# Query and key norm path of the next image: inverse norms computed after a transpose, with reordered schedule steps and PSUM bank assignment

A Trainium2 kernel in raw Bass, reviewed for correctness before it was run.

## The reference

~~~python
import numpy as np
import jax
import jax.numpy as jnp
def _softmax(x, axis=-1):
    return jax.nn.softmax(x, axis=axis)
def _gelu(x):
    return jax.nn.gelu(x, approximate=True)
def _silu(x):
    return jax.nn.silu(x)
def _sigmoid(x):
    return jax.nn.sigmoid(x)
def _layernorm(x, axis=-1, eps=1e-05):
    m = jnp.mean(x, axis=axis, keepdims=True)
    v = jnp.var(x, axis=axis, keepdims=True)
    return (x - m) / jnp.sqrt(v + eps)
def _scatter_add(tgt, idx, src, axis=0):
    return tgt.at[idx].add(src)
def _segment_sum(src, seg, n):
    return jax.ops.segment_sum(src, seg, n)
kernel_name = 'mk_vit_tower_d1_tok_img1024_r4_29ede4'
def setup_inputs(seed: int=0):
    np.random.seed(seed)
    _w = jnp.asarray
    def _rec_inputs():
        import jax
        import jax.numpy as jnp
        _rk = jax.random.key(seed)
        x = jax.random.uniform(jax.random.fold_in(_rk, 1), (32, 3, 256, 256), jnp.float32, 0.0, 1)
        return x
    x = _rec_inputs()
    def _L0_tok_setup():
        import jax, jax.numpy as jnp
        import numpy as np
        _GRAY_W = (0.2989, 0.587, 0.114)
        key = jax.random.key(seed)
        x = jax.random.uniform(key, (32, 3, 256, 256), dtype=jnp.float32)
        sx = jnp.array([[-3.0, 0.0, 3.0], [-10.0, 0.0, 10.0], [-3.0, 0.0, 3.0]], dtype=jnp.float32)
        scharr = jnp.stack([sx, sx.T])[:, None, :, :]
        return {'x': x, 'scharr': scharr}
    _L0_tok_all = _L0_tok_setup()
    _L0_tok_in = {k: v for k, v in _L0_tok_all.items() if k in ('scharr',)}
    del _L0_tok_all
    def _L0_attn_setup():
        import jax, jax.numpy as jnp
        import numpy as np
        B, N, DIM = (4, 256, 256)
        H, DH = (16, 64)
        NUM_MEM = 4
        TOPK = 64
        QK_SCALE = 10.0
        def l2norm(t, eps=1e-12):
            return t / jnp.clip(jnp.linalg.norm(t, axis=-1, keepdims=True), eps)
        key = jax.random.key(seed)
        ks = jax.random.split(key, 12)
        s = 0.02
        inp = {'x': jax.random.normal(ks[0], (B, N, DIM), dtype=jnp.float32), 'Wq': jax.random.normal(ks[1], (DIM, H * DH), dtype=jnp.float32) * s, 'Wk': jax.random.normal(ks[2], (DIM, H * DH), dtype=jnp.float32) * s, 'Wv': jax.random.normal(ks[3], (DIM, H * DH), dtype=jnp.float32) * s, 'W_pre_th': jax.random.normal(ks[4], (H, H), dtype=jnp.float32) * (1.0 / H) ** 0.5, 'W_post_th': jax.random.normal(ks[5], (H, H), dtype=jnp.float32) * (1.0 / H) ** 0.5, 'mem_k': jax.random.normal(ks[6], (H, NUM_MEM, DH), dtype=jnp.float32), 'mem_v': jax.random.normal(ks[7], (H, NUM_MEM, DH), dtype=jnp.float32), 'head_scale_params': jnp.ones((1, H, 1, 1), dtype=jnp.float32), 'Wg': jax.random.normal(ks[8], (DIM, H * DH), dtype=jnp.float32) * s, 'bg': jnp.ones((H * DH,), dtype=jnp.float32), 'Wo': jax.random.normal(ks[9], (H * DH, DIM), dtype=jnp.float32) * s}
        return inp
    _L0_attn_all = _L0_attn_setup()
    _L0_attn_in = {k: v for k, v in _L0_attn_all.items() if k in ('Wq', 'Wk', 'Wv', 'W_pre_th', 'W_post_th', 'mem_k', 'mem_v', 'head_scale_params', 'Wg', 'bg', 'Wo')}
    del _L0_attn_all
    def _L0_ffn_setup():
        import jax, jax.numpy as jnp
        import numpy as np
        B, S, D = (4, 512, 256)
        N_EXPERTS, EXPERT_SIZE = (16, 64)
        WIDTH = N_EXPERTS * EXPERT_SIZE
        key = jax.random.key(seed)
        k_x, k_w1, k_w2, k_g = jax.random.split(key, 4)
        x = jax.random.normal(k_x, (B, S, D), dtype=jnp.float32)
        w1 = jax.random.normal(k_w1, (D, WIDTH), dtype=jnp.float32) / np.sqrt(D).astype(np.float32)
        b1 = jnp.zeros((WIDTH,), dtype=jnp.float32)
        w2 = jax.random.normal(k_w2, (WIDTH, D), dtype=jnp.float32) / np.sqrt(WIDTH).astype(np.float32)
        b2 = jnp.zeros((D,), dtype=jnp.float32)
        return {'x': x, 'w1': w1, 'b1': b1, 'w2': w2, 'b2': b2}
    _L0_ffn_all = _L0_ffn_setup()
    _L0_ffn_in = {k: v for k, v in _L0_ffn_all.items() if k in ('w1', 'b1', 'w2', 'b2')}
    del _L0_ffn_all
    return {'x': x, 'L0_tok_scharr': _L0_tok_in['scharr'], 'L0_attn_Wq': _L0_attn_in['Wq'], 'L0_attn_Wk': _L0_attn_in['Wk'], 'L0_attn_Wv': _L0_attn_in['Wv'], 'L0_attn_W_pre_th': _L0_attn_in['W_pre_th'], 'L0_attn_W_post_th': _L0_attn_in['W_post_th'], 'L0_attn_mem_k': _L0_attn_in['mem_k'], 'L0_attn_mem_v': _L0_attn_in['mem_v'], 'L0_attn_head_scale_params': _L0_attn_in['head_scale_params'], 'L0_attn_Wg': _L0_attn_in['Wg'], 'L0_attn_bg': _L0_attn_in['bg'], 'L0_attn_Wo': _L0_attn_in['Wo'], 'L0_ffn_w1': _L0_ffn_in['w1'], 'L0_ffn_b1': _L0_ffn_in['b1'], 'L0_ffn_w2': _L0_ffn_in['w2'], 'L0_ffn_b2': _L0_ffn_in['b2']}
def reference(x, L0_tok_scharr, L0_attn_Wq, L0_attn_Wk, L0_attn_Wv, L0_attn_W_pre_th, L0_attn_W_post_th, L0_attn_mem_k, L0_attn_mem_v, L0_attn_head_scale_params, L0_attn_Wg, L0_attn_bg, L0_attn_Wo, L0_ffn_w1, L0_ffn_b1, L0_ffn_w2, L0_ffn_b2):
    import jax
    import jax.numpy as jnp
    def _L0_tok_ref(x, scharr):
        import jax, jax.numpy as jnp
        import numpy as np
        _GRAY_W = (0.2989, 0.587, 0.114)
        w = jnp.asarray(_GRAY_W, dtype=x.dtype)
        gray = jnp.einsum('bchw,c->bhw', x, w)[:, None]
        edges = jax.lax.conv_general_dilated(gray, scharr, window_strides=(1, 1), padding='SAME', dimension_numbers=('NCHW', 'OIHW', 'NCHW'))
        abs_edges = jnp.sqrt(jnp.square(edges))
        edge = abs_edges.sum(axis=1) / 2
        return edge
    def _L0_attn_ref(x, Wq, Wk, Wv, W_pre_th, W_post_th, mem_k, mem_v, head_scale_params, Wg, bg, Wo):
        import jax, jax.numpy as jnp
        import numpy as np
        B, N, DIM = (4, 256, 256)
        H, DH = (16, 64)
        NUM_MEM = 4
        TOPK = 64
        QK_SCALE = 10.0
        def l2norm(t, eps=1e-12):
            return t / jnp.clip(jnp.linalg.norm(t, axis=-1, keepdims=True), eps)
        b, n, _ = x.shape
        q = (x @ Wq).reshape(b, n, H, DH).transpose(0, 2, 1, 3)
        k = (x @ Wk).reshape(b, n, H, DH).transpose(0, 2, 1, 3)
        v = (x @ Wv).reshape(b, n, H, DH).transpose(0, 2, 1, 3)
        mk = jnp.broadcast_to(mem_k[None], (b, H, NUM_MEM, DH))
        mv = jnp.broadcast_to(mem_v[None], (b, H, NUM_MEM, DH))
        k = jnp.concatenate([mk, k], axis=2)
        v = jnp.concatenate([mv, v], axis=2)
        q = l2norm(q)
        k = l2norm(k)
        dots = jnp.einsum('bhid,bhjd->bhij', q, k) * QK_SCALE
        dots = jnp.einsum('hg,bgij->bhij', W_pre_th, dots)
        mask_value = -jnp.finfo(dots.dtype).max
        j = n + NUM_MEM
        col_pos = jnp.arange(j) - NUM_MEM
        causal = jnp.arange(n)[:, None] < col_pos[None, :]
        dots = jnp.where(causal[None, None], mask_value, dots)
        top = jax.lax.top_k(dots, TOPK)[0]
        vk = top[..., -1:]
        dots = jnp.where(dots < vk, mask_value, dots)
        attn = jax.nn.softmax(dots, axis=-1)
        attn = jnp.einsum('hg,bgij->bhij', W_post_th, attn)
        out = jnp.einsum('bhij,bhjd->bhid', attn, v)
        out = out * head_scale_params
        out = out.transpose(0, 2, 1, 3).reshape(b, n, H * DH)
        gates = x @ Wg + bg
        out = out * jax.nn.sigmoid(gates)
        return out @ Wo
    def _L0_ffn_ref(x, w1, b1, w2, b2):
        import jax, jax.numpy as jnp
        import numpy as np
        B, S, D = (4, 512, 256)
        N_EXPERTS, EXPERT_SIZE = (16, 64)
        WIDTH = N_EXPERTS * EXPERT_SIZE
        h = jax.nn.relu(jnp.einsum('bsd,dw->bsw', x, w1) + b1)
        return jnp.einsum('bsw,wd->bsd', h, w2) + b2
    h = _L0_tok_ref(x, L0_tok_scharr)
    h = h + _L0_attn_ref(_layernorm(h, axis=-1), L0_attn_Wq, L0_attn_Wk, L0_attn_Wv, L0_attn_W_pre_th, L0_attn_W_post_th, L0_attn_mem_k, L0_attn_mem_v, L0_attn_head_scale_params, L0_attn_Wg, L0_attn_bg, L0_attn_Wo)
    h = h + _L0_ffn_ref(_layernorm(h, axis=-1), L0_ffn_w1, L0_ffn_b1, L0_ffn_w2, L0_ffn_b2)
    return h
_drawn_inputs = setup_inputs
def setup_inputs(seed=0):
    import zlib
    import numpy as np
    out = dict(_drawn_inputs(seed))
    spreads = {'L0_attn_head_scale_params': (1.0, 0.6),
     'L0_attn_bg': (1.0, 0.6),
     'L0_ffn_b1': (0.0, 0.324),
     'L0_ffn_b2': (0.0, 0.1)}
    factors = {'L0_attn_Wk': 3.85, 'L0_attn_W_pre_th': 2.764, 'L0_attn_mem_k': 3.49, 'L0_attn_Wg': 8.0}
    for name, (base, spread) in spreads.items():
        noise = np.random.default_rng([zlib.crc32(name.encode()), seed]).standard_normal(out[name].shape)
        drawn = base * np.exp(spread * noise) if base else spread * noise
        out[name] = jnp.asarray(drawn.astype(out[name].dtype))
    for name, factor in factors.items():
        out[name] = (out[name] * factor).astype(out[name].dtype)
    return out
~~~

## The kernel before

This version passed the check below.

Parts that the change does not touch are left out, as marked.

~~~python
from contextlib import ExitStack
import concourse.bass as bass
from concourse import mybir
F32 = mybir.dt.float32
ALU = mybir.AluOpType
ACT = mybir.ActivationFunctionType
P = 128
GRAY = (0.2989, 0.587, 0.114)
LN_EPS = 1e-5
NORM_EPS = 1e-12
QK_SCALE = 10.0
TOPK = 64
MASKED = -1e30
TAKEN = -3e38
SCHEDULE = {
    0: (("next", "load_x"), ("cur", "v")),
    1: (("prev", "project"), ("next", "gray")),
    2: (("next", "halo"), ("prev", "norm2"), ("cur", "keep_h"), ("cur", "gate")),
    3: (("prev", "xn2_t"), ("next", "edges")),
    4: (("next", "norm1"),),
    5: (("next", "xn_t"), ("next", "q")),
    6: (("next", "k"),),
    7: (("next", "sum_q"), ("prev", "ffn_up")),
    8: (("next", "sum_k"),),
    9: (("next", "scale_k"),),
    10: (("prev", "ffn_down"),),
    12: (("next", "dots1"),),
    13: (("next", "dots0"),),
    15: (("cur", "values"),),
}
class Tally:
    def __init__(self, eng):
        self.eng, self.seen = eng, {}
    def __call__(self, sem, events=1):
        self.seen[sem.name] = (sem, self.seen.get(sem.name, (sem, 0))[1] + events)
        return self.seen[sem.name][1]
    def peek(self, sem, events=1):
        return self.seen.get(sem.name, (sem, 0))[1] + events
    def settle(self):
        for sem, events in self.seen.values():
            self.eng.sem_inc(sem, -events)
        self.seen = {}
def vit_layer(nc, x, scharr, Wq, Wk, Wv, W_pre, W_post, mem_k, mem_v, head_scale, Wg, bg, Wo, w1, b1, w2, b2, out):
    B, C, N, D = x.shape
    H, MEM, DH = mem_k.shape
    HD = H * DH
    KT = D // P
    TT = N // P
    FT = HD // P
    WF = w1.shape[1] // P
    J = MEM + N
    R = P // H
    NB = N // R
    NP = NB // 2
    J0 = MEM + P
    I1 = P - R
    REST = J - 2 * P
# ... lines 58 to 60 left out
    ORDER = [p for n in range(NP // 2) for p in (NP - 1 - n, n)]
# ... lines 62 to 68 left out
    with ExitStack() as ctx:
        def sb(name, shape):
            return ctx.enter_context(nc.sbuf_tensor(name, shape, F32))
        def sem(name):
            return ctx.enter_context(nc.semaphore(name))
# ... lines 74 to 106 left out
        by_row = sb("by_row", [P, 2, 2, J])
        scores = sb("scores", [P, 4, 2, J])
        probs = sb("probs", [P, 2, 2, J])
        work = sb("work", [P, 2, J])
        mix_n = sb("mix_n", [P, 2, 2, P])
        pt0 = sb("pt0", [P, H, N])
        pt1 = sb("pt1", [P, H, N - I1])
        heads_t = sb("heads_t", [P, FT, N])
        stats = sb("stats", [P, TT, 6])
        mv = sb("mv", [P, TT, 2])
        rstd = sb("rstd", [P, TT])
        shift = sb("shift", [P, TT])
        qscale = sb("qscale", [P, TT, 4, 4])
        top8 = sb("top8", [P, 2, 8])
        cut8 = sb("cut8", [P, 2, 8])
        neg_max = sb("neg_max", [P, 2, 2])
        total = sb("total", [P, 2, 2])
        inv_total = sb("inv_total", [P, 2, 2])
        halo = edge_hi[32:35, 0:TT * D].rearrange("p (t d) -> p t d", t=TT)
        halo_w = edge_lo[32:35]
        abs_v = wide[:, 0:2, :]
        def q_scale(t, h):
            f = h // 2
            r = 2 * (f // 4) + h % 2
            return qscale[:, t, f % 4, r:r + 1]
        v_rest = edge_hi[0:REST, :]
        pt_rest = edge_lo[0:REST].rearrange("p a b c -> p (a b c)")[:, 0:H * R].rearrange("p (h r) -> p h r", h=H)
        banks = [ctx.enter_context(nc.psum_tensor(f"bank{i}", [P, 512], F32)) for i in range(4)]
        score_ps = [ctx.enter_context(nc.psum_tensor(f"score_ps{i}", [P, 512], F32)) for i in range(2)]
        pt_ps = [ctx.enter_context(nc.psum_tensor(f"pt_ps{i}", [P, 512], F32)) for i in range(2)]
        loaded_pool = sem("loaded_pool")
        loaded_pe = sem("loaded_pe")
        zeroed = sem("zeroed")
        gray_halo = sem("gray_halo")
        const_pe = sem("const_pe")
        const_act = sem("const_act")
        const_dve = sem("const_dve")
        pool_step = sem("pool_step")
        act_step = sem("act_step")
        dve_step = sem("dve_step")
        block_step = [sem(f"block_step{k}") for k in range(2)]
        pe_act = [sem(f"bank{i}_full_for_act") for i in range(4)]
        pe_dve = [sem(f"bank{i}_full_for_dve") for i in range(4)]
        bank_free = [sem(f"bank{i}_free") for i in range(4)]
# ... lines 151 to 161 left out
        squares_ready = sem("squares_ready")
        squares_used = sem("squares_used")
        sums_ready = sem("sums_ready")
        rnorm_ready = sem("rnorm_ready")
        dots_ready = sem("dots_ready")
        mem_v_here = sem("mem_v_here")
        gates_ready = sem("gates_ready")
        xn2_done = sem("xn2_done")
        h_kept = sem("h_kept")
        scores_copied = sem("scores_copied")
        out_ready = sem("out_ready")
        out_stored = sem("out_stored")
        by_row_here = [sem(f"by_row_here{i}") for i in range(2)]
        by_row_free = [sem(f"by_row_free{i}") for i in range(2)]
        score_full = [sem(f"score_full{k}") for k in range(2)]
        score_free = [sem(f"score_free{k}") for k in range(2)]
        scores_ready = sem("scores_ready")
        scores_free = sem("scores_free")
        max_ready = sem("max_ready")
        exp_ready = sem("exp_ready")
        inv_ready = sem("inv_ready")
        mix_ready = sem("mix_ready")
        pt_full = [sem(f"pt_full{k}") for k in range(2)]
        pt_free = [sem(f"pt_free{k}") for k in range(2)]
        block = ctx.enter_context(nc.Block())
        UNITS = ([f"v.{i}" for i in range(5)] + ["project"] + [f"gate.{i}" for i in range(4)] + ["xn2_t", "edges.0", "edges.1"]
                 + ["xn_t"] + [f"q.{i}" for i in range(4)] + [f"k.{i}" for i in range(4)] + ["sum_q"]
                 + [f"ffn_up.{i}" for i in range(4)] + ["sum_k", "q_scale"] + [f"scale_k.{i}" for i in range(4)] + ["ffn_down"]
                 + [f"dots1.{h}" for h in range(16)] + [f"dots0.{i}" for i in range(8)] + [f"values.{i}" for i in range(4)])
        BANK = {u: i % 4 for i, u in enumerate(UNITS)}
        def bank(u):
            return banks[BANK[u]]
        def run(eng, settle, prologue, background, core=None, after=None, lag=0, drain=None):
            def steps(s, first, last, i):
                for whose, step in SCHEDULE.get(s, ()):
                    if not (whose == "prev" and first or whose == "next" and last):
                        background(step, i)
            def batch(first, last, i):
                for s in range(NP):
                    if core:
                        core(s, first, last)
                    steps(s - lag, first, last, i)
                    if after:
                        after(s, first, last)
                settle()
            prologue()
            for s in range(NP):
                for whose, step in SCHEDULE.get(s, ()):
                    if whose == "next":
                        background(step, -1)
            for part in (core, after):
                if part:
                    part(None, True, False)
            settle()
            batch(True, False, 0)
            with eng.Fori(1, B - 1) as i:
                batch(False, False, i)
            batch(False, True, B - 1)
            if drain:
                drain()
# ... lines 222 to 226 left out
        def _(sp):
            tally = Tally(sp)
            def prologue():
# ... lines 230 to 254 left out
                for dst, src in ((wq_sb, Wq), (wk_sb, Wk), (wv_sb, Wv), (wg_sb, Wg), (w1_sb, w1)):
                    sp.dma_start(dst[:], src.rearrange("(k p) n -> p k n", p=P)).then_inc(loaded_pe, 16)
                sp.dma_start(w2_sb[:], w2.rearrange("(k p) n -> p k n", p=P)).then_inc(loaded_pe, 16)
            def regroup(s):
# ... lines 259 to 261 left out
                for k in range(2):
                    b = 2 * p + k
                    src = dots0 if b < NB // 2 else dots1
                    i0 = R * (b % (NB // 2))
                    sp.dma_start(by_row[:, r, k, 0:cols(b)], src[i0:i0 + R, :, 0:cols(b)]).then_inc(by_row_here[r], 16)
            def background(step, i):
                if step == "ffn_down":
# ... lines 269 to 277 left out
        def _(pool):
            tally = Tally(pool)
            def chain(ins):
                ins.then_inc(pool_step, 1)
                pool.wait_ge(pool_step, tally(pool_step))
            def prologue():
# ... lines 284 to 323 left out
            def normalise_prepare():
# ... lines 325 to 329 left out
                pool.sem_inc(rstd_ready, 1)
            def square(src):
                pool.wait_ge(qk_copied, tally(qk_copied))
                for u in range(FT // 2):
                    pool.tensor_tensor(heads_t[:, 2 * u:2 * u + 2, :], src[:, 2 * u:2 * u + 2], src[:, 2 * u:2 * u + 2],
                                       ALU.mult).then_inc(squares_ready, 1)
            def mask_future(s):
                pool.wait_ge(scores_copied, tally(scores_copied))
# ... lines 338 to 347 left out
            def background(step, i):
                if step == "norm2":
                    normalise_prepare()
                if step == "keep_h":
                    chain(pool.tensor_copy(h_cur[:], h_new[:]))
                    pool.sem_inc(h_kept, 1)
                if step == "gray":
                    pool.wait_ge(x_here, tally(x_here, 16))
                    inner = gray[:, :, 1:D + 1]
                    chain(pool.tensor_scalar(inner, x_in[:, 0], GRAY[0], 1.0, ALU.mult, ALU.mult))
                    for c in (1, 2):
                        chain(pool.tensor_scalar(x_in[:, c], x_in[:, c], GRAY[c], 1.0, ALU.mult, ALU.mult))
                        chain(pool.tensor_tensor(inner, inner, x_in[:, c], ALU.add))
                    pool.sem_inc(gray_ready, 1)
                    pool.sem_inc(x_used, 1)
                    pool.sem_inc(gray_halo, 1)
                if step == "xn2_t":
                    pool.wait_ge(xn2_done, tally(xn2_done))
                    for t in range(TT):
                        chain(pool.tensor_tensor(h_mid[:, t], h_mid[:, t], b2_sb[:], ALU.add))
                    pool.sem_inc(h_mid_ready, 1)
                if step == "edges":
                    pool.wait_ge(abs_ready, tally(abs_ready))
                    chain(pool.tensor_tensor(h_new[:], h_new[:], abs_v, ALU.add))
                    pool.sem_inc(h_ready, 1)
                if step == "norm1":
                    normalise_prepare()
                if step == "q":
                    square(q_t)
                if step == "sum_q":
                    pool.wait_ge(squares_used, tally(squares_used))
                    square(k_t[:, :, MEM:J])
                if step == "sum_k":
                    pool.wait_ge(sums_ready, tally(sums_ready))
                    flat = xn[:].rearrange("p a n -> p (a n)")
                    chain(pool.tensor_scalar(flat, flat, NORM_EPS * NORM_EPS, 1.0, ALU.max, ALU.mult))
                    chain(pool.tensor_tensor(flat, flat, power[:].to_broadcast([P, 2 * N]), ALU.pow))
                    pool.sem_inc(rnorm_ready, 1)
            run(pool, tally.settle, prologue, background, core)
        @block.tensor
        def _(pe):
            tally = Tally(pe)
            def take_bank(u):
                pe.wait_ge(bank_free[BANK[u]], tally(bank_free[BANK[u]]))
                return bank(u)
            def copied(u):
                pe.wait_ge(bank_free[BANK[u]], tally.peek(bank_free[BANK[u]]))
            def prologue():
                for k in range(2):
                    pe.sem_inc(score_free[k], 1)
                    pe.sem_inc(pt_free[k], 1)
                for i in range(4):
                    pe.sem_inc(bank_free[i], 1)
                pe.wait_ge(const_pe, tally(const_pe))
                pe.wait_ge(loaded_pe, tally(loaded_pe, 16 * 6))
                ps = take_bank("scale_k.0")
                pe.transpose(ps[:, 0:H * MEM], dots0[0:H * MEM, 0, 0:P], ident[0:H * MEM, 0:H * MEM]
                             ).then_inc(pe_act[BANK["scale_k.0"]], 1)
                ps = take_bank("scale_k.1")
                for f in range(2):
                    mm = pe.transpose(ps[:, P * f:P * f + P], head_sel[:, f].rearrange("p g r -> p (g r)"), ident[:])
                mm.then_inc(pe_act[BANK["scale_k.1"]], 1)
            def score_products(s):
                r = s % 2
# ... lines 412 to 435 left out
            def values():
# ... lines 437 to 439 left out
                for g in range(FT // 2):
                    u = f"values.{g}"
                    ps = take_bank(u)
                    for f in (2 * g, 2 * g + 1):
                        for n, (vals, pt, i0) in enumerate(((v_sb[:, 0], pt0, 0), (v_sb[:, 1], pt1, I1), (v_rest, pt_rest, N - R))):
                            for e in range(2):
                                h = 2 * f + e
                                o = ps[DH * e:DH * e + DH, N * (f % 2) + i0:N * (f % 2) + N]
                                mm = pe.matmul(o, vals[:, DH * h:DH * h + DH], pt[:, h, :], start=(n == 0), stop=(n == 2))
                    mm.then_inc(pe_dve[BANK[u]], 1)
            def project():
                for g in range(FT // 2):
                    copied(f"values.{g}")
                ps = take_bank("project")
                for t in range(TT):
                    for f in range(FT):
                        mm = pe.matmul(ps[:, D * t:D * t + D], heads_t[:, f, P * t:P * t + P], wo_sb[:, f, :],
                                       start=(f == 0), stop=(f == FT - 1))
                mm.then_inc(pe_dve[BANK["project"]], 1)
            def features(name, w, src, units):
                for u in range(units):
                    ps = take_bank(f"{name}.{u}")
                    for e in range(2):
                        f = 2 * u + e
                        for c in range(KT):
                            mm = pe.matmul(ps[:, N * e:N * e + N], w[:, c, P * f:P * f + P], src[:, c],
                                           start=(c == 0), stop=(c == KT - 1))
                    mm.then_inc(pe_act[BANK[f"{name}.{u}"]], 1)
            def sums_of_squares(u):
                ps = take_bank(u)
                for f in range(FT):
# ... lines 471 to 473 left out
                    mm = pe.matmul(ps[g:g + 32, 0:N], head_sel[:, f // 4, 0, :], heads_t[:, f, :],
                                   start=(f < 4), stop=(f >= 4))
                mm.then_inc(pe_act[BANK[u]], 1)
            def transposes(u, dst_act):
                ps = take_bank(u)
                for c in range(KT):
                    for t in range(TT):
                        mm = pe.transpose(ps[:, N * c + P * t:N * c + P * t + P], xn[:, t, P * c:P * c + P], ident[:])
                mm.then_inc(dst_act[BANK[u]], 1)
            def dots(name, t, heads, n):
                ps = take_bank(name)
                for at, h in enumerate(heads):
                    rows = slice(DH * (h % 2), DH * (h % 2) + DH)
                    mm = pe.matmul(ps[:, n * at:n * at + n], q_t[rows, h // 2, P * t:P * t + P], k_t[rows, h // 2, 0:n],
                                   start=True, stop=True)
                mm.then_inc(pe_act[BANK[name]], 1)
            def background(step, i):
                if step == "dots1":
# ... lines 492 to 499 left out
                if step == "v":
                    for u in range(4):
                        ps = take_bank(f"v.{u}")
                        jt, half = divmod(u, 2)
                        for c in range(KT):
                            mm = pe.matmul(ps[:], xn_t[:, c, P * jt:P * jt + P], wv_sb[:, c, 512 * half:512 * half + 512],
                                           start=(c == 0), stop=(c == KT - 1))
                        mm.then_inc(pe_act[BANK[f"v.{u}"]], 1)
                    ps = take_bank("v.4")
                    for c in range(KT):
                        for half in range(2):
                            mm = pe.matmul(ps[32 * half:32 * half + REST, :], xn_t[:, c, 2 * P:J],
                                           wv_sb[:, c, 512 * half:512 * half + 512], start=(c == 0), stop=(c == KT - 1))
                    mm.then_inc(pe_act[BANK["v.4"]], 1)
                if step == "gate":
                    features("gate", wg_sb, xn_t[:, :, MEM:J], FT // 2)
# ... lines 516 to 518 left out
                if step == "edges":
                    pe.wait_ge(gray_ready, tally(gray_ready))
                    pe.wait_ge(halo_here, tally(halo_here, 16 * 6))
                    for k in range(2):
                        ps = take_bank(f"edges.{k}")
                        for t in range(TT):
                            for dx in range(3):
                                pe.matmul(ps[:, D * t:D * t + D], bands[:, k, dx, :], gray[:, t, dx:dx + D],
                                          start=(dx == 0), stop=False)
                            mm = pe.matmul(ps[:, D * t:D * t + D], halo_w[:, k, t, :], halo[:, t, :], start=False, stop=True)
                        mm.then_inc(pe_act[BANK[f"edges.{k}"]], 1)
                if step == "ffn_up":
                    copied("xn2_t")
                    features("ffn_up", w1_sb, xn2_t, WF // 2)
                if step == "xn_t":
                    pe.wait_ge(xn_ready, tally(xn_ready, 2))
                    transposes("xn_t", pe_act)
                if step == "ffn_down":
                    for u in range(WF // 2):
                        copied(f"ffn_up.{u}")
                    ps = take_bank("ffn_down")
                    for t in range(TT):
                        for f in range(WF):
                            mm = pe.matmul(ps[:, D * t:D * t + D], wide[:, f, P * t:P * t + P], w2_sb[:, f, :],
                                           start=(f == 0), stop=(f == WF - 1))
                    mm.then_inc(pe_dve[BANK["ffn_down"]], 1)
                if step == "q":
                    copied("xn_t")
                    features("q", wq_sb, xn_t[:, :, MEM:J], FT // 2)
                if step == "k":
                    features("k", wk_sb, xn_t[:, :, MEM:J], FT // 2)
                if step in ("sum_q", "sum_k"):
                    sums_of_squares(step)
                if step == "scale_k":
                    pe.wait_ge(rnorm_ready, tally(rnorm_ready))
                    ps = take_bank("q_scale")
                    for t in range(TT):
                        mm = pe.transpose(ps[:, P * t:P * t + P], xn[:, 0, P * t:P * t + P], ident[:])
                    mm.then_inc(pe_act[BANK["q_scale"]], 1)
                    for g in range(4):
                        ps = take_bank(f"scale_k.{g}")
                        rows = slice(32 * g, 32 * g + 32)
                        for e in range(2):
                            mm = pe.matmul(ps[:, N * e:N * e + N], head_back[rows, e, :], xn[rows, 1, :], start=True, stop=True)
                        mm.then_inc(pe_dve[BANK[f"scale_k.{g}"]], 1)
                if step == "dots0":
                    for u in range(8):
                        h = 4 * (u // 2) + u % 2
                        dots(f"dots0.{u}", 0, [h, h + 2], J0)
            run(pe, tally.settle, prologue, background, core)
        @block.scalar
        def _(act):
            tally = Tally(act)
            def full(u):
                act.wait_ge(pe_act[BANK[u]], tally(pe_act[BANK[u]]))
                return bank(u)
            def both(ins, u, ready):
                ins.then_inc(act_step, 1)
                act.wait_ge(act_step, tally(act_step))
                act.sem_inc(bank_free[BANK[u]], 1)
                act.sem_inc(ready, 1)
            def free(ins, u):
                ins.then_inc(bank_free[BANK[u]], 1)
            def halves(ps):
                return ps[:].rearrange("p (e n) -> p e n", e=2)
            def prologue():
# ... lines 585 to 588 left out
                act.wait_ge(const_act, tally(const_act))
                ps = full("scale_k.0")
                for e in range(2):
                    rows = slice(DH * e, DH * e + DH)
                    src = ps[rows, 0:H * MEM].rearrange("p (f e m) -> p f e m", e=2, m=MEM)[:, :, e, :]
                    ins = act.copy(k_t[rows, :, 0:MEM], src)
                free(ins, "scale_k.0")
                free(act.copy(head_back[:], full("scale_k.1")[:, 0:2 * P].rearrange("p (f n) -> p f n", f=2)), "scale_k.1")
            def copy_scores(s):
                act.wait_ge(scores_free, tally(scores_free))
                for k in range(2):
# ... lines 600 to 602 left out
                    if k == 0:
                        ins.then_inc(score_free[0], 1)
                ins.then_inc(act_step, 1)
                act.wait_ge(act_step, tally(act_step))
                act.sem_inc(score_free[1], 1)
                act.sem_inc(scores_copied, 1)
                act.sem_inc(by_row_free[s % 2], 1)
            def exponentials(s):
                act.wait_ge(max_ready, tally(max_ready))
                for k in range(2):
# ... lines 613 to 615 left out
                    act.activation(probs[:, s % 2, k, 0:n], scores[:, s % 4, k, 0:n], ACT.Exp,
                                   bias=neg_max[:, s % 2, k:k + 1], scale=-1.0 if kind == "low" else 1.0,
                                   accum_out=total[:, s % 2, k:k + 1] if kind == "all" else None).then_inc(exp_ready, 1)
            def normalise_mix(s):
                act.wait_ge(inv_ready, tally(inv_ready))
                for k in range(2):
                    act.mul(mix_n[:, s % 2, k, :], post_mix[:], inv_total[:, s % 2, k:k + 1]).then_inc(mix_ready, 1)
            def copy_probs(s):
                for k in range(2):
# ... lines 625 to 627 left out
                    for t, j0 in enumerate(range(0, n, P)):
# ... lines 629 to 632 left out
                        ins = act.copy(dst, src)
                    ins.then_inc(pt_free[k], 1)
            def core(s, first, last):
                if s is None:
# ... lines 637 to 643 left out
                if s + 1 < NP or not last:
                    exponentials((s + 1) % NP)
                copy_probs(s)
            def normalise(src, t_ready):
                for t in range(TT):
                    act.activation(xn[:, t], src[:, t], ACT.Identity, bias=shift[:, t:t + 1], scale=rstd[:, t:t + 1]
                                   ).then_inc(xn_ready, 1)
            def background(step, i):
                if step == "dots1":
                    for h in range(H):
                        u = f"dots1.{h}"
                        ps = full(u)
                        free(act.mul(dots1[:, h, :], ps[:, 0:J], q_scale(1, h)), u)
                if step == "dots0":
                    for n in range(8):
                        u = f"dots0.{n}"
                        ps = full(u)
                        h = 4 * (n // 2) + n % 2
                        for e in range(2):
                            ins = act.mul(dots0[:, h + 2 * e, :], ps[:, J0 * e:J0 * e + J0], q_scale(0, h + 2 * e))
                        both(ins, u, dots_ready) if n == 7 else free(ins, u)
                if step == "scale_k":
                    ps = full("q_scale")
                    src = ps[:, 0:TT * P].rearrange("p (t g r) -> p t g r", t=TT, g=4)
                    for t in range(TT):
                        ins = act.mul(qscale[:, t], src[:, t, :, 0:4], QK_SCALE)
                    free(ins, "q_scale")
                if step == "v":
                    for n in range(5):
                        u = f"v.{n}"
                        ps = full(u)
                        jt, half = divmod(n, 2)
                        if n == 4:
                            for half in range(2):
                                ins = act.copy(v_rest[:, 512 * half:512 * half + 512], ps[32 * half:32 * half + REST, :])
                            free(ins, u)
                            continue
                        ins = act.copy(v_sb[:, jt, 512 * half:512 * half + 512], ps[:])
                        if n != 1:
                            free(ins, u)
                            continue
                        ins.then_inc(act_step, 1)
                        act.wait_ge(act_step, tally(act_step))
                        act.sem_inc(bank_free[BANK[u]], 1)
                        act.dma_start(v_sb[0:MEM, 0, :].rearrange("m (h d) -> m h d", h=H),
                                      mem_v.rearrange("h m d -> m h d")).then_inc(mem_v_here, 16)
                if step == "gate":
                    for n in range(FT // 2):
                        u = f"gate.{n}"
                        ps = full(u)
                        for e in range(2):
                            f = 2 * n + e
                            ins = act.activation(gate_t[:, f, :], ps[:, N * e:N * e + N], ACT.Tanh,
                                                 bias=half_bg[:, f:f + 1], scale=0.5)
                        both(ins, u, gates_ready) if n == FT // 2 - 1 else free(ins, u)
                if step == "norm2":
                    act.wait_ge(rstd_ready, tally(rstd_ready))
                    normalise(h_mid, None)
                if step == "xn2_t":
                    u = "xn2_t"
                    ps = full(u)
                    act.wait_ge(out_stored, tally(out_stored, 16))
                    both(act.copy(xn2_t[:], halves(ps)), u, xn2_done)
                if step == "edges":
                    act.wait_ge(h_kept, tally(h_kept))
                    for k, dst in ((0, h_new[:]), (1, abs_v)):
                        u = f"edges.{k}"
                        ps = full(u)
                        ins = act.activation(dst, halves(ps), ACT.Abs, scale=0.5)
                        both(ins, u, abs_ready) if k == 1 else free(ins, u)
                if step == "ffn_up":
                    for n in range(WF // 2):
                        u = f"ffn_up.{n}"
                        ps = full(u)
                        for e in range(2):
                            f = 2 * n + e
                            ins = act.activation(wide[:, f, :], ps[:, N * e:N * e + N], ACT.Relu, bias=b1_sb[:, f:f + 1])
                        free(ins, u)
                if step == "norm1":
                    act.wait_ge(rstd_ready, tally(rstd_ready))
                    normalise(h_new, None)
                if step == "xn_t":
                    free(act.copy(xn_t[:, :, MEM:J], halves(full("xn_t"))), "xn_t")
                if step in ("q", "k"):
                    dst = q_t if step == "q" else k_t[:, :, MEM:J]
                    for n in range(FT // 2):
                        u = f"{step}.{n}"
                        ps = full(u)
                        ins = act.copy(dst[:, 2 * n:2 * n + 2], halves(ps))
                        both(ins, u, qk_copied) if n == FT // 2 - 1 else free(ins, u)
                if step in ("sum_q", "sum_k"):
                    n = ("sum_q", "sum_k").index(step)
                    ps = full(step)
                    both(act.copy(xn[:, n], ps[:, 0:N]), step, (squares_used, sums_ready)[n])
                if step == "halo":
                    act.wait_ge(gray_halo, tally(gray_halo))
                    for dx in range(3):
                        act.dma_start(halo[dx:dx + 1, 0, :], gray[0:1, 1, dx:dx + D]).then_inc(halo_here, 16)
                        act.dma_start(halo[dx:dx + 1, 1, :], gray[P - 1:P, 0, dx:dx + D]).then_inc(halo_here, 16)
                if step == "load_x":
                    act.wait_ge(x_used, tally(x_used))
                    act.dma_start(x_in[:], x[i + 1].rearrange("c (t p) d -> p c t d", p=P)).then_inc(x_here, 16)
            run(act, tally.settle, prologue, background, core)
            act.wait_ge(out_stored, tally(out_stored, 16))
        @block.vector
        def _(dve):
            tally = Tally(dve)
            def full(u):
                dve.wait_ge(pe_dve[BANK[u]], tally(pe_dve[BANK[u]]))
                return bank(u)
            def prologue():
                dve.wait_ge(const_dve, tally(const_dve))
                mem = slice(0, H * MEM)
                dve.scalar_tensor_tensor(out=dots0[mem, 1, 0:DH], in0=dots1[mem, 5, 0:DH], scalar=1.0,
                                         in1=dots1[mem, 5, 0:DH], op0=ALU.mult, op1=ALU.mult,
                                         accum_out=total[mem, 0, 0:1]).then_inc(mv_ready, 1)
            def find_cut(s):
                dve.wait_ge(scores_ready, tally(scores_ready, 2))
                p = ORDER[s]
                plans = [plan(2 * p + k) for k in range(2)]
                src = [scores[:, s % 4, k, 0:cols(2 * p + k)] for k in range(2)]
                wrk = [work[:, k, 0:cols(2 * p + k)] for k in range(2)]
                for k in range(2):
                    dve.max(top8[:, k, :], src[k]).then_inc(block_step[k], 1)
                for k in range(2):
                    dve.wait_ge(block_step[k], tally(block_step[k]))
                    if plans[k][0] == "low":
                        dve.tensor_scalar(src[k], src[k], -1.0, None, ALU.mult).then_inc(block_step[k], 1)
                for k in range(2):
                    if plans[k][0] == "low":
                        dve.wait_ge(block_step[k], tally(block_step[k]))
                dve.tensor_scalar(neg_max[:, s % 2, :], top8[:, :, 0], -1.0, None, ALU.mult).then_inc(max_ready, 1)
                for k in range(2):
                    if plans[k][0] == "low":
                        dve.max(cut8[:, k, :], src[k]).then_inc(block_step[k], 1)
                for r in range(1, 8):
                    for k in range(2):
# ... lines 781 to 786 left out
                    for k in range(2):
                        if r < plans[k][1]:
                            dve.wait_ge(block_step[k], tally(block_step[k]))
                            dve.max(cut8[:, k, :], wrk[k]).then_inc(block_step[k], 1)
            def cut_and_sum(s):
                p = ORDER[s]
# ... lines 793 to 814 left out
            def after(s, first, last):
                if s is None:
                    find_cut(0)
                elif s + 1 < NP or not last:
                    find_cut((s + 1) % NP)
            def moments(src):
                for t in range(TT):
                    dve.bn_stats(stats[:, t, :], src[:, t]).then_inc(dve_step, 1)
                for t in range(TT):
                    dve.wait_ge(dve_step, tally(dve_step))
                    dve.bn_aggr(mv[:, t, :], stats[:, t, :]).then_inc(mv_ready, 1)
            def gate_heads():
                for g in range(FT // 2):
# ... lines 828 to 832 left out
                    dve.scalar_tensor_tensor(out=heads_t[:, fs, :], in0=gate_t[:, fs, :], scalar=1.0,
                                             in1=ps[:].rearrange("p (f n) -> p f n", n=N), op0=ALU.add, op1=ALU.mult
                                             ).then_inc(bank_free[BANK[u]], 1)
            def background(step, i):
                if step == "project":
                    ps = full("project")
                    dve.tensor_tensor(h_mid[:], h_cur[:], ps[:].rearrange("p (t d) -> p t d", t=TT), ALU.add).then_inc(dve_step, 1)
                    dve.wait_ge(dve_step, tally(dve_step))
                    dve.sem_inc(bank_free[BANK["project"]], 1)
# ... lines 842 to 854 left out
                if step == "scale_k":
                    for n in range(FT // 2):
# ... lines 857 to 859 left out
                        dve.tensor_tensor(keys, keys,
                                          ps[:].rearrange("p (e n) -> p e n", e=2), ALU.mult).then_inc(bank_free[BANK[u]], 1)
            run(dve, tally.settle, prologue, background, core, after, 1, gate_heads)
_INS = ["x", "L0_tok_scharr", "L0_attn_Wq", "L0_attn_Wk", "L0_attn_Wv", "L0_attn_W_pre_th", "L0_attn_W_post_th", "L0_attn_mem_k",
        "L0_attn_mem_v", "L0_attn_head_scale_params", "L0_attn_Wg", "L0_attn_bg", "L0_attn_Wo", "L0_ffn_w1", "L0_ffn_b1",
        "L0_ffn_w2", "L0_ffn_b2"]
def kernel(**inputs):
# ... lines 867 to 872 left out
    for name in _INS:
        a = _np.ascontiguousarray(inputs[name])
        arrays[f"in_{name}_dram"] = a
        args.append(nc.dram_tensor(f"in_{name}_dram", a.shape, _mybir.dt.from_np(a.dtype), kind="ExternalInput").ap())
    n, _, rows, width = inputs["x"].shape
    out = nc.dram_tensor("out_dram", (n, rows, width), _mybir.dt.float32, kind="ExternalOutput").ap()
# ... lines 879 to 882 left out
~~~

## The change

The inverse norms of q and k used to be raised to the power on GpSimd over a full `[128, 512]` tile, although only 16 of the 128 rows hold heads. The new version first transposes the sums of squares on TensorE, so that each token row holds 16 packed head sums, and runs max and pow on `[128, 4, 4]` pieces only. The q part stays in `qscale` as a per-token scale. The k part is transposed back into `norm_cols` and spread over the keys by the existing `head_back` matmuls. The schedule gains a `norms` step at 8, and `scale_k` moves to step 10 behind `ffn_down`, which gives GpSimd time to finish.

~~~diff
--- before.py
+++ after.py
@@ -20,11 +20,10 @@
     4: (("next", "norm1"),),
     5: (("next", "xn_t"), ("next", "q")),
     6: (("next", "k"),),
     7: (("next", "sum_q"), ("prev", "ffn_up")),
-    8: (("next", "sum_k"),),
-    9: (("next", "scale_k"),),
-    10: (("prev", "ffn_down"),),
+    8: (("next", "sum_k"), ("next", "norms")),
+    10: (("prev", "ffn_down"), ("next", "scale_k")),
     12: (("next", "dots1"),),
     13: (("next", "dots0"),),
     15: (("cur", "values"),),
 }
@@ -124,8 +123,11 @@
         inv_total = sb("inv_total", [P, 2, 2])
         halo = edge_hi[32:35, 0:TT * D].rearrange("p (t d) -> p t d", t=TT)
         halo_w = edge_lo[32:35]
         abs_v = wide[:, 0:2, :]
+        sums_q, sums_k = xn[:, 0, :], xn[:, 1, :]
+        norm_rows = xn[:, 0, :].rearrange("p (t n) -> p t n", t=TT)
+        norm_cols = xn[:, 1, :]
         def q_scale(t, h):
             f = h // 2
             r = 2 * (f // 4) + h % 2
             return qscale[:, t, f % 4, r:r + 1]
@@ -185,9 +187,9 @@
         pt_free = [sem(f"pt_free{k}") for k in range(2)]
         block = ctx.enter_context(nc.Block())
         UNITS = ([f"v.{i}" for i in range(5)] + ["project"] + [f"gate.{i}" for i in range(4)] + ["xn2_t", "edges.0", "edges.1"]
                  + ["xn_t"] + [f"q.{i}" for i in range(4)] + [f"k.{i}" for i in range(4)] + ["sum_q"]
-                 + [f"ffn_up.{i}" for i in range(4)] + ["sum_k", "q_scale"] + [f"scale_k.{i}" for i in range(4)] + ["ffn_down"]
+                 + [f"ffn_up.{i}" for i in range(4)] + ["sum_k", "norms", "ffn_down", "k_norms"] + [f"scale_k.{i}" for i in range(4)]
                  + [f"dots1.{h}" for h in range(16)] + [f"dots0.{i}" for i in range(8)] + [f"values.{i}" for i in range(4)])
         BANK = {u: i % 4 for i, u in enumerate(UNITS)}
         def bank(u):
             return banks[BANK[u]]
@@ -376,13 +378,16 @@
                     square(q_t)
                 if step == "sum_q":
                     pool.wait_ge(squares_used, tally(squares_used))
                     square(k_t[:, :, MEM:J])
-                if step == "sum_k":
+                if step == "norms":
                     pool.wait_ge(sums_ready, tally(sums_ready))
-                    flat = xn[:].rearrange("p a n -> p (a n)")
-                    chain(pool.tensor_scalar(flat, flat, NORM_EPS * NORM_EPS, 1.0, ALU.max, ALU.mult))
-                    chain(pool.tensor_tensor(flat, flat, power[:].to_broadcast([P, 2 * N]), ALU.pow))
+                    keys = norm_rows.rearrange("p t (g r) -> p t g r", g=4)[:, :, :, 0:4]
+                    for t in range(TT):
+                        for norms in (keys[:, t], qscale[:, t]):
+                            chain(pool.tensor_scalar(norms, norms, NORM_EPS * NORM_EPS, 1.0, ALU.max, ALU.mult))
+                            chain(pool.tensor_tensor(norms, norms, power[:].unsqueeze(2).to_broadcast([P, 4, 4]), ALU.pow))
+                    chain(pool.tensor_scalar(qscale[:], qscale[:], QK_SCALE, 1.0, ALU.mult, ALU.mult))
                     pool.sem_inc(rnorm_ready, 1)
             run(pool, tally.settle, prologue, background, core)
         @block.tensor
         def _(pe):
@@ -548,19 +553,28 @@
                 if step == "k":
                     features("k", wk_sb, xn_t[:, :, MEM:J], FT // 2)
                 if step in ("sum_q", "sum_k"):
                     sums_of_squares(step)
+                if step == "norms":
+                    copied("sum_q")
+                    copied("sum_k")
+                    ps = take_bank("norms")
+                    for n, src in enumerate((sums_q, sums_k)):
+                        for t in range(TT):
+                            mm = pe.transpose(ps[:, N * n + P * t:N * n + P * t + P], src[:, P * t:P * t + P], ident[:])
+                    mm.then_inc(pe_act[BANK["norms"]], 1)
                 if step == "scale_k":
                     pe.wait_ge(rnorm_ready, tally(rnorm_ready))
-                    ps = take_bank("q_scale")
+                    ps = take_bank("k_norms")
                     for t in range(TT):
-                        mm = pe.transpose(ps[:, P * t:P * t + P], xn[:, 0, P * t:P * t + P], ident[:])
-                    mm.then_inc(pe_act[BANK["q_scale"]], 1)
+                        mm = pe.transpose(ps[:, P * t:P * t + P], norm_rows[:, t, :], ident[:])
+                    mm.then_inc(pe_act[BANK["k_norms"]], 1)
+                    copied("k_norms")
                     for g in range(4):
                         ps = take_bank(f"scale_k.{g}")
                         rows = slice(32 * g, 32 * g + 32)
                         for e in range(2):
-                            mm = pe.matmul(ps[:, N * e:N * e + N], head_back[rows, e, :], xn[rows, 1, :], start=True, stop=True)
+                            mm = pe.matmul(ps[:, N * e:N * e + N], head_back[rows, e, :], norm_cols[rows], start=True, stop=True)
                         mm.then_inc(pe_dve[BANK[f"scale_k.{g}"]], 1)
                 if step == "dots0":
                     for u in range(8):
                         h = 4 * (u // 2) + u % 2
@@ -661,14 +675,15 @@
                         h = 4 * (n // 2) + n % 2
                         for e in range(2):
                             ins = act.mul(dots0[:, h + 2 * e, :], ps[:, J0 * e:J0 * e + J0], q_scale(0, h + 2 * e))
                         both(ins, u, dots_ready) if n == 7 else free(ins, u)
+                if step == "norms":
+                    ps = full("norms")
+                    for t in range(TT):
+                        act.copy(qscale[:, t], ps[:, P * t:P * t + P].rearrange("p (g r) -> p g r", g=4)[:, :, 0:4])
+                    both(act.copy(norm_rows, ps[:, N:N + TT * P].rearrange("p (t n) -> p t n", t=TT)), "norms", sums_ready)
                 if step == "scale_k":
-                    ps = full("q_scale")
-                    src = ps[:, 0:TT * P].rearrange("p (t g r) -> p t g r", t=TT, g=4)
-                    for t in range(TT):
-                        ins = act.mul(qscale[:, t], src[:, t, :, 0:4], QK_SCALE)
-                    free(ins, "q_scale")
+                    free(act.copy(norm_cols, full("k_norms")[:, 0:N]), "k_norms")
                 if step == "v":
                     for n in range(5):
                         u = f"v.{n}"
                         ps = full(u)
@@ -733,9 +748,10 @@
                         both(ins, u, qk_copied) if n == FT // 2 - 1 else free(ins, u)
                 if step in ("sum_q", "sum_k"):
                     n = ("sum_q", "sum_k").index(step)
                     ps = full(step)
-                    both(act.copy(xn[:, n], ps[:, 0:N]), step, (squares_used, sums_ready)[n])
+                    ins = act.copy((sums_q, sums_k)[n], ps[:, 0:N])
+                    both(ins, step, squares_used) if n == 0 else free(ins, step)
                 if step == "halo":
                     act.wait_ge(gray_halo, tally(gray_halo))
                     for dx in range(3):
                         act.dma_start(halo[dx:dx + 1, 0, :], gray[0:1, 1, dx:dx + D]).then_inc(halo_here, 16)
~~~

## The check

The check is the build for the chip, then a run in the instruction-level simulator with its race detector on. The run must end, and the outputs must be finite and agree with the reference within bounds. The ways it can end:

A. it passes
B. a data race: two accesses to the same memory (SBUF, PSUM or DRAM) that nothing orders, a PSUM bank conflict among them
C. a semaphore race: a wait that different increments can meet, or an increment or clear that is not ordered with a wait and can change what the wait sees
D. deadlock or hang: instructions wait on each other for ever, whether the build finds the cycle, the simulator stops, or the run times out
E. NaN or inf turns up in an output or on the way
F. wrong values: finite, but they differ from the reference by more than the check allows
G. a read of memory that was never written or still holds another tile's data, or an access out of bounds
H. the build refuses the kernel: no space, an operand or instruction that the hardware rules do not allow, or a check of the builder such as low-precision accumulation
I. the chip stops the program with an error

## The review, before the run

**`xn` is reused four times, so it carries the most risk.**
- ScalarE writes `sums_q` and `sums_k`. TensorE reads them after `copied("sum_q")` and `copied("sum_k")`.
- ScalarE overwrites `xn[:, 0]` with `norm_rows` only after `full("norms")`. That increment sits on the last of the four transposes, so both sums have been read.
- GpSimd edits `keys` in place after `sums_ready`. `both` raises it only once the last copy has completed, and the two `qscale` copies come before that copy on the same engine.
- TensorE reads `norm_rows` after `rnorm_ready`.
- ScalarE then writes `norm_cols` over `xn[:, 1]`, whose last reader it has already waited for. `copied("k_norms")` holds the matmuls until that copy lands.
- The next writer is `norm2` or `norm1`, behind the `dots1` and `dots0` banks. Safe.

**`qscale`** is now shared by ScalarE and GpSimd. GpSimd finishes before `rnorm_ready`. ScalarE's `dots1` follows its own `full("k_norms")`, which TensorE raises after waiting for `rnorm_ready`. The next image's copy follows this image's `dots0` on ScalarE. Safe.

**Banks.**
- The new indices are `sum_k` 27, `norms` 28, `ffn_down` 29, `k_norms` 30, `scale_k` 31–34, `dots1` 35–50, `dots0` 51–58 and `values` 59–62.
- The banks are therefore 3, 0, 1, 2, then 3, 0, 1, 2 for `scale_k`.
- `norms` follows `ffn_up.1` in bank 0, and `k_norms` follows `ffn_up.3` in bank 2. ScalarE frees both of those earlier units.
- Each `take_bank` waits for every earlier take of its bank, so two units are never open in one bank.
- The DVE order on bank 1 is `ffn_down`, `scale_k.2`, `values.2`, `project`, the same as on TensorE. The prologue's `scale_k.0` and `scale_k.1` now use banks 3 and 0, consistently on both sides.

**Counts.** `squares_used`, `sums_ready` and `rnorm_ready` each get one increment and one wait per image, in the prologue pass as well. `sum_k` changes from `both` to `free`, and GpSimd no longer waits in that step. All three new steps are "next", so they drop out together in the last batch.

**Deadlock, the tightest place.**
- `scale_k.2` needs bank 1, which `ffn_down` holds. VectorE runs one step late, so it frees that bank at s=11. TensorE therefore stands in step 10 until VectorE has passed `core(11)`.
- `core(11)` should need only `exponentials(11)`, issued in ScalarE's `core(10)` after `find_cut(11)` from VectorE's `after(10)`. Neither needs TensorE's `core(11)`.
- `k_norms` needs ScalarE's step 10, which comes after its `core(10)`. TensorE already waits on ScalarE within one step at `copied("xn_t")`.
- GpSimd's wait at step 8 is for ScalarE's step 8, as it was before. No cycle found.
- The body of `cut_and_sum` is not shown, so this is the least proven link.

**Layout.**
- `sums_of_squares` fills all 128 rows, so the transposes read nothing unwritten.
- Column `32g + r` becomes `[g, r]`, and `0:4` matches `q_scale`, where r is `2 * (f // 4) + h % 2`.
- Columns r ≥ 4 of `norm_rows` stay zero and meet zero rows of `head_back`. Previously they held 1e12.
- `norms` uses 512 fp32 columns, exactly one bank. The PSUM skill page allows one matmul output at most one bank, and each transpose here writes 128 columns.

**Operands.** `power` was already broadcast from one column, and `unsqueeze(2).to_broadcast([P, 4, 4])` keeps that. GpSimd touches only SBUF. The `[P, 4, 4]` patterns have two free dimensions and `qscale[:]` has three. The matmul operands keep their start partitions of 32g.

**Numerics.** Max, pow and the factor 10 come in the same order for each head. Only the place of the transpose changes, so the top-64 choice should hold.

**Least trust:** `take_bank("scale_k.2")` waiting on the lagging VectorE, and after it the hand-over chain on `xn`.

Chances: A 86%, B 3%, C 2%, D 4%, E 1%, F 2%, G 0.5%, H 1%, I 0.5%.

Forecast: A.

## The result

The version passed the check.

## Which parts matter

Each of these was run through the same check:

- the change without its part at lines 24 to 26 (from `8: (("next", "sum_k"),),`) of the kernel before: deadlocked ("DeadlockException: Deadlock detected! / simulate(): machine quiescent with 27 timeline(s) still parked — deadlock: /   core 0 I-2492: parked on SemWait { wait: SyncWait { sync_type: semaphore, id: 114, ant_name: Some("bank2_full_for_act"), wait_mode: sem_ge_imm, wait_value: Some(4), wait_reg: None }, receive_overhead_ns: 8 }")
- the change without its part at lines 562 to 562 (from `mm = pe.matmul(ps[:, N * e:N * e + N], head_back[rows, e, :], xn[rows,`) of the kernel before: passed the check

## Why

**Schedule and step bodies must change together.** The new `rnorm_ready` increment stands in GpSimd's `if step == "norms":`, and only `("next", "norms")` in `SCHEDULE` calls it.

The run that kept the old schedule lines shows the dependence. ScalarE was parked on `bank2_full_for_act` with `wait_value: Some(4)`. In the new `UNITS`, `k_norms` has index 30 and so bank 2. In the pass before the first batch only "next" steps run, so bank 2 fills for ScalarE are `q.0` (1), `k.0` (2), `sum_q` (3) and `k_norms` (4). The parked wait is therefore `full("k_norms")`.

The holder is TensorE. In `scale_k`, `pe.wait_ge(rnorm_ready, tally(rnorm_ready))` stands before the `k_norms` transposes, and nothing raises that semaphore. So ScalarE waits for TensorE, which waits for a GpSimd step that never runs. TensorE's half follows from the code; the printed message shows only ScalarE.

**`xn` as four buffers.**
- ScalarE writes `norm_rows` over `sums_q` only after `full("norms")`, which the last of the four transposes raises.
- The later write of `norm_cols` over `sums_k` comes after that same wait, and also after `full("k_norms")`.
- `copied("k_norms")` is a guard that is easily forgotten. `scale_k.0` uses bank 3, so `take_bank` would not wait for the copy out of bank 2. The matmuls of `scale_k.0` could then read `norm_cols` while ScalarE writes it. Not run.
- `copied("sum_q")` and `copied("sum_k")` do the same for the two copies that feed the first transposes. They wait until every earlier take of banks 2 and 3 is freed, which covers `ffn_up.3` where it lies between.

**`qscale` across three engines.** GpSimd now writes the final value, and ScalarE reads it in `dots1` and `dots0` with no direct wait on GpSimd. The order runs from `pool.sem_inc(rnorm_ready, 1)` to TensorE's wait, then to the `k_norms` increment, then to ScalarE's `full("k_norms")`. Issuing the `k_norms` transposes ahead of the `rnorm_ready` wait would cut that path and read `norm_rows` too early. `qscale` itself would still be ordered by ScalarE's `full` on the `dots1` units, whose increments TensorE issues after the same wait. Not run.

**Banks.** `norms`, `ffn_down`, `k_norms` and `scale_k.0` to `.3` lie in banks 0, 1, 2, 3, 0, 1, 2. Each `take_bank` counts all earlier takes of its bank, and both sides look up the same `BANK`. The prologue's uses of `scale_k.0` and `scale_k.1` therefore move on TensorE and ScalarE together.

**The wait on VectorE inside step 10.** `scale_k.2` needs bank 1 back from `ffn_down`, and VectorE serves that step one trip late (`steps(s - lag, first, last, i)`). The full run ended, so this wait resolves. No run isolates the move of `scale_k` from step 9 to step 10, or the order of the two entries there.

**Numbers.** Max and pow are the same operations as before, now on `[P, 4, 4]` pieces; the factor 10 moves from ScalarE's `act.mul` to one GpSimd `tensor_scalar` over `qscale[:]`. Column `32g + r` maps to `[g, r]`, as `q_scale` expects. The passing check confirms the layout.

**What the second run says.** Without the line that uses `norm_cols[rows]`, the kernel passed. `xn[rows, 1, :]` names the same bytes, so that line is only a renaming and tests nothing about order.

**Not settled.** Which guards are strictly needed, how much slack the step 10 wait has, and how `power` and `head_sel`, from which the prologue makes `head_back`, are filled, since those lines are left out.

## On a chip

In `norms`, the two copies into `qscale` carry no increment of their own, and GpSimd relies on the completion of the later `norm_rows` copy. The Trainium skill, "PSUM — Partial Sum Buffer", calls ScalarE's queue strict FIFO, but nothing shown measures when the earlier writes land. Nothing shown speaks to the accuracy of `ALU.pow` on a chip either.

## The review in hindsight

The forecast was right. Two steps decided it: following `xn` through its four contents with a wait named for each hand-over, and finding a path that orders ScalarE's reads of `qscale`, through `full("k_norms")`, "which TensorE raises after waiting for `rnorm_ready`". The run with the old schedule lines parked ScalarE on exactly that `k_norms` hand-over.

The review named `take_bank("scale_k.2")` waiting on VectorE as the least proven link. The full run resolves it, but no run isolates it.

There are two real flaws. "Columns r ≥ 4 of `norm_rows` stay zero and meet zero rows of `head_back`" is stated as fact, though the values of `head_sel` are set in lines left out; it should have been marked as an assumption. "All three new steps" is loose: only `norms` is a new step name, while `sum_k` stays at step 8 and `scale_k` moves to step 10.

## What to carry to other kernels

When a step is split in two, check that every engine's new body is reached from the schedule, because a semaphore raised only in an unscheduled step parks its waiter for ever. Where one buffer holds several contents in turn, name the wait for each hand-over, and do not count on a bank wait when the next unit uses another bank. When an engine reads data that another now writes, follow the whole chain of semaphores between them. A part whose removal still passes may be only another name for the same bytes.
